# A change to a kernel

A Trainium2 kernel in raw Bass. Each change is traced through the code before it is run; then its result is given, and at the end why.

## The inputs

From the reference program:

~~~python
kernel_name = 'mk_adj_resnorm_d1_adj_r2_e34f85'
_drawn_inputs = setup_inputs
def setup_inputs(seed: int=0):
    np.random.seed(seed)
    _w = jnp.asarray
    def _rec_inputs():
        import jax
        import jax.numpy as jnp
        _gk = jax.random.key(seed)
        x = 7.22e-05 + 1 * jax.random.normal(jax.random.fold_in(_gk, 1), (8, 1024, 256), jnp.float32)
        _a = jax.random.bernoulli(jax.random.fold_in(_gk, 2), 0.00390625, (1024, 1024))
        _a = jnp.logical_or(_a, jnp.swapaxes(_a, -1, -2))
        _a = jnp.logical_or(_a, jnp.eye(1024, dtype=bool))
        _af = _a.astype(jnp.float32)
        _af = _af * jax.random.uniform(jax.random.fold_in(_gk, 3), (1024, 1024), jnp.float32, 0.05, 0.00390622)
        adj = _af
        return (x, adj)
    x, adj = _rec_inputs()
    def _L0_gnn_setup():
        import jax, jax.numpy as jnp
        import numpy as np
        B, N, D, T = (64, 128, 256, 3)
        def _lin(v, W, b):
            return jnp.einsum('...i,oi->...o', v, W) + b
        key = jax.random.key(seed)
        ks = jax.random.split(key, 12)
        s2 = 1.0 / np.sqrt(2 * D)
        s1 = 1.0 / np.sqrt(D)
        return {'x': jax.random.normal(ks[0], (B, N, D), jnp.float32), 'in_mat': jax.random.uniform(ks[1], (N, N), jnp.float32) / N, 'out_mat': jax.random.uniform(ks[2], (N, N), jnp.float32) / N, 'w3_w': jax.random.normal(ks[3], (D, 2 * D), jnp.float32) * s2, 'w3_b': jnp.zeros((D,), jnp.float32), 'u3_w': jax.random.normal(ks[4], (D, D), jnp.float32) * s1, 'u3_b': jnp.zeros((D,), jnp.float32), 'w4_w': jax.random.normal(ks[5], (D, 2 * D), jnp.float32) * s2, 'w4_b': jnp.zeros((D,), jnp.float32), 'w5_w': jax.random.normal(ks[6], (D, 2 * D), jnp.float32) * s2, 'w5_b': jnp.zeros((D,), jnp.float32), 'u5_w': jax.random.normal(ks[7], (D, D), jnp.float32) * s1, 'u5_b': jnp.zeros((D,), jnp.float32)}
    _L0_gnn_all = _L0_gnn_setup()
    _L0_gnn_in = {k: v for k, v in _L0_gnn_all.items() if k in ('w3_w', 'w3_b', 'u3_w', 'u3_b', 'w4_w', 'w4_b', 'w5_w', 'w5_b', 'u5_w', 'u5_b')}
    del _L0_gnn_all
    return {'x': x, 'adj': adj, 'L0_gnn_w3_w': _L0_gnn_in['w3_w'], 'L0_gnn_w3_b': _L0_gnn_in['w3_b'], 'L0_gnn_u3_w': _L0_gnn_in['u3_w'], 'L0_gnn_u3_b': _L0_gnn_in['u3_b'], 'L0_gnn_w4_w': _L0_gnn_in['w4_w'], 'L0_gnn_w4_b': _L0_gnn_in['w4_b'], 'L0_gnn_w5_w': _L0_gnn_in['w5_w'], 'L0_gnn_w5_b': _L0_gnn_in['w5_b'], 'L0_gnn_u5_w': _L0_gnn_in['u5_w'], 'L0_gnn_u5_b': _L0_gnn_in['u5_b']}
def setup_inputs(seed=0):
    import zlib
    import numpy as np
    out = dict(_drawn_inputs(seed))
    spreads = {'L0_gnn_w3_b': (0.0, 0.46),
     'L0_gnn_u3_b': (0.0, 0.407),
     'L0_gnn_w4_b': (0.0, 0.8),
     'L0_gnn_w5_b': (0.0, 0.1),
     'L0_gnn_u5_b': (0.0, 0.1)}
    factors = {'L0_gnn_w3_w': 2.983, 'L0_gnn_w4_w': 7.184}
    for name, (base, spread) in spreads.items():
        noise = np.random.default_rng([zlib.crc32(name.encode()), seed]).standard_normal(out[name].shape)
        drawn = base * np.exp(spread * noise) if base else spread * noise
        out[name] = jnp.asarray(drawn.astype(out[name].dtype))
    for name, factor in factors.items():
        out[name] = (out[name] * factor).astype(out[name].dtype)
    return out
~~~

## The kernel

This version passes the check below. Parts that the changes do not touch are left out, as marked.

~~~python
from contextlib import ExitStack
import concourse.bass as bass
from concourse import mybir
F32 = mybir.dt.float32
F32R = mybir.dt.float32r
ALU = mybir.AluOpType
ACT = mybir.ActivationFunctionType
P = 128
STEPS = 3
EPS = 1e-5
DMA = 16
EXCHANGE = 16 * DMA
FIRST, HOME = 16512, 17920
STREAM, S3, A12, S4 = (0, 0), (0, 1), (1, 0), (1, 1)
# ... lines 15 to 23 stand in the diff
    KT = N // P
    DT = D // P
    CH = 512
    CHUNKS = N // CH
    TAIL = CH // P
    KC = KT // 2
    PAIRS = B // 2
    POS = 2 * STEPS
    assert CHUNKS == 2 and DT == 2 and B % 2 == 0 and N % CH == 0
    with ExitStack() as ctx:
        def sb(name, shape, dt=F32):
            return ctx.enter_context(nc.sbuf_tensor(name, shape, dt))
        def sem(name):
            return ctx.enter_context(nc.semaphore(name))
        ident = sb("ident", [P, P])
        bias_in = sb("bias_in", [P, 5, DT])
        bias = sb("bias", [P, 3, DT])
# ... lines 41 to 54 left out
        with nc.sbuf_tensor("adj_whole", [P, 2, 2, KC, CHUNKS, CH], F32) as adj_whole:
            pass
        adj_ops = sb("adj_ops", [P, 2, 2, KC, CHUNKS, CH], F32R)
        with nc.sbuf_tensor("adjT", [P, KT, CHUNKS, CH], F32) as adjT:
            pass
        adj_sums = sb("adj_sums", [P, KT, CHUNKS, CH], F32R)
        W = ("u3", "w4", "dz", "w5", "u5")
        w_hi = {w: sb(f"{w}T_hi", [P, DT, D], F32R) for w in W}
        w_lo = {w: sb(f"{w}T_lo", [P, DT, D], F32R) for w in W}
        tiles = sb("node_tiles", [P, 5, 2, CH], F32R)
        with nc.sbuf_tensor("weight_rows", [P, 4, 2 * CH], F32) as weight_rows:
            pass
        agg = sb("agg", [P, 2, 2, DT, CH], F32R)
        hT = [sb(f"hT{i}", [P, Q, DT, N // Q]) for i in range(2)]
        rbuf = sb("rbuf", [P, Q, CH])
        h_nodes = sb("h_nodes", [P, Q, DT, KT, SQ])
# ... lines 71 to 86 stand in the diff
            return t.rearrange("p k d -> p (k d)")[:, i * 4 * P:(i + 1) * 4 * P]
        def first_sums(w, low):
            return sums_of(h_nodes[:].rearrange("p i a k d -> p i (a k d)"), w, low)
        def halves_of(t):
            return [t.rearrange("p a b -> p (a b)")[:, i * N:(i + 1) * N] for i in range(2)]
        adj_row = halves_of(rbuf[:]) + halves_of(h_nodes[:].rearrange("p i a k d -> p i (a k d)"))
        adj_row += halves_of(x_res[:]) + halves_of(hT[1][:].rearrange("p r a n -> p r (a n)"))
        w_row = {w: weight_rows[:, i, :].rearrange("p (a i) -> p a i", a=DT) for i, w in enumerate(("w3", "w4", "w5"))}
        w_row["dz"] = w_row["w3"]
        w_row["u3"] = weight_rows[:, 3, 0:CH].rearrange("p (a i) -> p a i", a=DT)
        w_row["u5"] = held[:, 0, :].rearrange("p (a i) -> p a i", a=DT)
# ... lines 98 to 101 left out
        S2_hi, S1_lo = (adj_sums[:, KC:KT, c, :] for c in range(CHUNKS))
        s_adj = [sem(f"adj_row_loaded{j}") for j in range(KT)]
        s_w = sem("weights_loaded")
# ... lines 105 to 110 stand in the diff
        s_sums_in = sem("weight_sums_loaded")
        s_D = sem("sums_of_C_whole")
        s_D_hi = sem("sums_of_C_hi_ready")
        s_D_lo = sem("sums_of_C_lo_ready")
        s_w_whole = sem("weights_kept_whole")
        s_split = sem("split_products_done")
        s_kept = sem("split_products_kept")
        s_whole = sem("split_outputs_whole")
# ... lines 119 to 123 left out
        s_res_free = sem("x_res_free")
# ... lines 125 to 160 left out
        s_S = sem("S_done")
        s_R = sem("R_done")
        s_Z = sem("Z_done")
        s_Va = sem("V_of_aggregate_done")
        s_V = sem("V_done")
        s_prep = sem("exchanged")
# ... lines 167 to 172 left out
        s_T = {m: sem(f"{m}_whole") for m in ("T1", "T2", "T4", "T3")}
        s_C11 = sem("C11_whole")
        s_C12 = sem("C12_whole")
        s_C22 = sem("C22_whole")
        s_C_hi = [[sem(f"C{c}{a}_hi_ready") for a in range(DT)] for c in range(CHUNKS)]
        s_C_lo = [[sem(f"C{c}{a}_lo_ready") for a in range(DT)] for c in range(CHUNKS)]
        s_h_hi = sem("h_hi_ready")
        s_r = sem("r_ready")
        s_rh_hi = sem("rh_hi_ready")
        s_z = sem("z_ready")
# ... lines 183 to 186 left out
        s_rh = sem("rh_ready")
        s_rh_lo = sem("rh_lo_ready")
# ... lines 189 to 205 left out
        def gates(c):
            return rbuf[:, 2 * c:2 * c + 2, :]
# ... lines 208 to 214 left out
        def by_feature(t):
            return t.rearrange("p (k i d) -> p k i d", k=KC, i=Q)
# ... lines 217 to 220 left out
        def rh_part(c, low, last):
            return moving(c, low) if last else agg[:, c, low]
        def wide(ps):
            return ps[:].rearrange("p a n -> p (a n)")
        def home(q, low):
            return adj_ops[:, q[0], low, :, q[1], :]
        def whole_home(q):
            return adj_ops[:, q[0], :, :, q[1], :].bitcast(F32)
        def D_part(m, low):
            return home(S4, low)[:, m - 1, :]
# ... lines 231 to 237 stand in the diff
            return len(KEPT) * (k - 1) + KEPT.index(m) + 1
        def nth_whole(k, m):
# ... lines 240 to 245 stand in the diff
            return slot[j] if j < 4 else slot[2 + j % 2]
        def turned(j, h):
            return wide(adj_slot(j)).rearrange("p (k r q) -> p k r q", r=Q, q=SQ)[:, h * KC:(h + 1) * KC]
        def first_columns(low, j, h):
            return adj_ops[:, h, low].rearrange("p k c (r j q) -> p k (c r) j q", r=2, j=KT)[:, :, :, j]
        def whole_columns(j, h):
            ks = slice(h * KC, (h + 1) * KC)
# ... lines 253 to 260 left out
        def nth(g, c):
            return 2 * g + c + 1
        def nth4(g, c, a):
            return 4 * g + 2 * c + a + 1
# ... lines 265 to 272 left out
        def kind(pos, first, last):
# ... lines 274 to 276 left out
        def _(sp):
# ... lines 278 to 284 left out
            def load_x_res(n):
                sp.dma_start(x_res[:], nat(x, n)).then_inc(s_xres, DMA)
# ... lines 287 to 293 left out
            def exchange_to_features(i_h, blocks, n):
                for half_ in range(2):
                    sp.wait_ge(s_blocks, nth(n, half_))
                    for i in (2 * half_, 2 * half_ + 1):
                        for r in range(Q):
                            sp.dma_start(hT[i_h][i * SQ:(i + 1) * SQ, r, :, :].rearrange("p a n -> p (a n)"),
                                         blocks[r * SQ:(r + 1) * SQ, i, :]).then_inc(s_prep, DMA)
# ... lines 301 to 314 left out
            sp.dma_start(saved[1], whole_home(S4)).then_inc(s_A22, DMA)
            def turn(p, pos, first=False, last=False):
# ... lines 317 to 324 left out
                if pos == 1:
                    sp.wait_ge(s_sums_saved, DMA)
                    sp.wait_ge(s_T["T3"], g)
                    sp.wait_ge(s_op_lo["B22"], g)
# ... lines 329 to 334 stand in the diff
                if fresh and prepare:
                    exchange_to_features(1 - i, x_res[:].rearrange("p (i k) d -> p i (k d)", i=Q), g + 1)
                elif not fresh:
                    exchange_to_nodes(s_blocks, g + 1, s_prep)
                if final and prepare:
                    sp.wait_ge(s_prep, EXCHANGE * (g + 2))
# ... lines 341 to 344 left out
                if first:
                    sp.wait_ge(s_S_lo, 2)
                    sp.dma_start(saved_S4, whole_home(S4)).then_inc(s_S4, DMA)
                    sp.wait_ge(s_sums_lo, len(SPLIT))
# ... lines 349 to 355 stand in the diff
                if pos == POS - 2 and last:
                    for c in range(CHUNKS):
                        for h in range(2):
                            sp.dma_start(last_tiles(c, h), last_rows(x, c, h)).then_inc(s_xin, DMA)
                if pos == POS - 1 and not last:
# ... lines 361 to 372 left out
        def _(pool):
# ... lines 374 to 380 left out
            nc.gpsimd.memset(large_home[:], 0.0).then_inc(s_res_free, 1)
            pool.wait_ge(s_half, 1)
            def rows(m, ks):
# ... lines 384 to 387 left out
                nc.gpsimd.tensor_tensor(shift[:, ks], minus_mean[:, ks], rstd[:, ks], ALU.mult).then_inc(s_shift, 1)
            def normalise_and_store(n):
                rows(n, slice(0, KT))
                pool.wait_ge(s_shift, n + 1)
                for k in range(KT):
                    row = nc.gpsimd.tensor_scalar(x_res[:, k, :], x_res[:, k, :], rstd[:, k:k + 1], shift[:, k:k + 1],
                                                  ALU.mult, ALU.add)
                row.then_inc(s_out, 1)
                pool.wait_ge(s_out, n + 1)
# ... lines 397 to 403 stand in the diff
            for h in range(2):
                ks = slice(TAIL + 2 * h, TAIL + 2 * h + 2)
                pool.wait_ge(s_end_eps, h + 1)
                nc.gpsimd.tensor_tensor(rstd[:, ks], var_eps[:, ks], minus_half[:, ks], ALU.pow).then_inc(s_end_rstd, 1)
        @block.tensor
        def _(pe):
            def product(ps, stationary, moving_, opens=True, closes=True, continues=False, outs=range(DT)):
# ... lines 411 to 418 left out
            def block_product(ps, m, hi, lo, adds=False):
                node = tiles[:, TILE[m]]
                for k in range(KC):
                    cols = slice(k * P, (k + 1) * P)
                    for n, (low, mov) in enumerate(((0, hi), (1, hi), (0, lo))):
                        last = nc.tensor.matmul(ps, node[:, low, cols], mov[:, k, :], start=not adds and k == n == 0,
                                                stop=k == KC - 1 and n == 2, skip_group_check=adds)
                return last
            def quarter(ps, w, m, moving_, opens=True):
                block = {1: (1, 0), 2: (0, 0), 4: (0, 1)}
                total = {5: 0, 6: 1, 7: 2, 3: 3}
                def stationary(low):
# ... lines 431 to 437 stand in the diff
                return last
            def C_parts(c, a):
                return agg[:, c, 0, a, :], agg[:, c, 1, a, :]
            def D_parts(m):
                return D_part(m, 0), D_part(m, 1)
            def S_block(ps, c, a, opens):
                for k in range(DT):
                    for n, (w_, low) in enumerate(((w_hi, 0), (w_lo, 0), (w_hi, 1))):
                        last = nc.tensor.matmul(ps, w_["u3"][:, k, a * P:(a + 1) * P], moving(c, low)[:, k, :],
                                                start=opens and k == n == 0, stop=k == DT - 1 and n == 2,
                                                skip_group_check=True)
                return last
# ... lines 450 to 455 left out
            def half_A(c, h, ks=range(KT)):
                def cols(t):
# ... lines 458 to 521 left out
            def turn(p, pos, first=False, last=False):
                g = POS * p + pos
                prepare = kind(pos, first, last)[2]
                def block_products():
                    pe.wait_ge(s_cand, nth4(g - 1, 0, 0))
# ... lines 527 to 529 left out
                    pe.wait_ge(s_cand, nth4(g - 1, 0, 1))
                    pe.wait_ge(s_op_lo["B21"], g)
                    block_product(Z, "B21", home(A12, 0), home(A12, 1)).then_inc(s_P[2], 1)
                    pe.wait_ge(s_S_lo, 4)
                    pe.wait_ge(s_held1, g)
                    pe.wait_ge(s_op_lo["T2"], g)
                    block_product(X, "T2", S2_hi, S2_lo, adds=True).then_inc(s_P[6], 1)
                    pe.wait_ge(s_cand, nth4(g - 1, 1, 0))
                    pe.wait_ge(s_op_lo["T1"], g)
                    block_product(Y, "T1", S1_hi, S1_lo).then_inc(s_P[5], 1)
# ... lines 540 to 545 left out
                    block_product(Y, "B22", home(S4, 0), home(S4, 1), adds=True).then_inc(s_P[3], 1)
                    pe.wait_ge(s_C22, g)
# ... lines 548 to 550 left out
                def do_first_R(c):
                    pe.wait_ge(s_w_lo, 3)
                    pe.wait_ge(s_bias_in, 1)
                    pe.wait_ge(s_C_lo[c][0], 1)
                    pe.wait_ge(s_C_lo[c][1], 1)
                    product(slot[2 + c], weight("w4"), aggregate(c), closes=False)
                    pe.wait_ge(s_h_lo, nth(g, c))
                    product(slot[2 + c], weight("u3"), halves(moving(c, 0), moving(c, 1)), opens=False
                            ).then_inc(s_R, 1)
                def do_R(c):
                    pe.wait_ge(s_h_lo, nth(g, c))
                    pe.wait_ge(s_step, nth(g - 1, c))
# ... lines 563 to 569 stand in the diff
                    product(slot[2 + c], weight("dz"), aggregate(c), opens=False, continues=True).then_inc(s_Z, 1)
                def V_from_aggregate(c):
                    product(slot[c], weight("w5"), aggregate(c), closes=False).then_inc(s_Va, 1)
                def V_from_h(c):
                    ps = slot[c]
                    for k in range(DT):
                        pe.wait_ge(s_rh_lo, nth4(g, c, k))
                        for a in range(DT):
                            for n, (s, low) in enumerate(((w_hi, 0), (w_lo, 0), (w_hi, 1))):
                                last_ = nc.tensor.matmul(ps[:, a, :], s["u5"][:, k, a * P:(a + 1) * P],
                                                         agg[:, c, low, k, :], start=False,
                                                         stop=k == DT - 1 and n == 2, skip_group_check=splits(pos))
                    last_.then_inc(s_V, 1)
                def last_V_from_h(c):
                    pe.wait_ge(s_rh_lo, nth4(g, c, 1))
                    for a in range(DT):
                        product(slot[c], weight("u5"), halves(moving(c, 0), moving(c, 1)), opens=False, outs=(a,)
                                ).then_inc(s_end_V, 1)
                def split_weights():
                    k = 4 * p + pos
                    pe.wait_ge(s_step, nth(g - 1, 1))
# ... lines 591 to 597 stand in the diff
                    pe.wait_ge(s_h_lo, nth(g, 1))
# ... lines 599 to 636 stand in the diff
                    return
                if first:
                    first_aggregate()
# ... lines 640 to 673 left out
        def _(act):
            def copy(dst, src):
                return nc.scalar.activation(dst, src, ACT.Copy)
            def normalise(m, t, rows):
                act.wait_ge(s_shift, m + 1)
                for k in rows:
                    row = nc.scalar.activation(t[:, k, :], t[:, k, :], ACT.Identity, scale=rstd[:, k:k + 1],
                                               bias=shift[:, k:k + 1])
                row.then_inc(s_out, 1)
            def adj_hi(j):
                for h in range(2):
                    act.wait_ge(s_adjT, 2 * j + h + 1)
                    copy(first_columns(0, j, h), turned(j, h)).then_inc(s_adj_hi, 1)
            def adj_whole(j):
# ... lines 688 to 717 left out
            def turn(p, pos, first=False, last=False):
# ... lines 719 to 722 left out
                def C_hi(c, a, src):
                    copy(agg[:, c, 0, a, :], src).then_inc(s_C_hi[c][a], 1)
                def h_hi(c):
                    copy(like_h(moving(c, 0)), chunk(i, c)).then_inc(s_h_hi, 1)
                def r(c):
# ... lines 728 to 734 left out
                    for a in range(DT):
                        gate = nc.scalar.activation(gates(c)[:, a, :], slot[2 + c][:, a, :], ACT.Sigmoid,
                                                    bias=bias[:, 1, a:a + 1])
                    gate.then_inc(s_r, 1)
                def z(c):
                    act.wait_ge(s_Z, nth(g, c))
                    for a in range(DT):
                        gate = nc.scalar.activation(slot[2 + c][:, a, :], slot[2 + c][:, a, :], ACT.Sigmoid,
                                                    bias=bias[:, 0, a:a + 1])
                    gate.then_inc(s_z, 1)
                def rh_hi(c):
                    act.wait_ge(s_rh, nth(g, c))
                    if prepare:
                        act.wait_ge(s_Va, nth(g, c))
                    else:
                        act.wait_ge(s_S, nth(g - 1, c))
                    for k in range(DT):
                        copy(rh_part(c, 0, not prepare)[:, k, :], gates(c)[:, k, :]).then_inc(s_rh_hi, 1)
# ... lines 753 to 775 left out
                def T1_T2_hi():
                    tile_of_S_free(0)
                    act.wait_ge(s_T["T1"], g + 1)
                    copy(tiles[:, TILE["T1"], 0, :], held_1).then_inc(s_op_hi["T1"], 1)
                    act.wait_ge(s_T["T2"], g + 1)
                    copy(tiles[:, TILE["T2"], 0, :], held_2).then_inc(s_op_hi["T2"], 1)
# ... lines 782 to 801 left out
                def S4_S1_hi():
                    act.wait_ge(s_A22, DMA)
                    act.wait_ge(s_S_f, 4)
                    copy(home(S4, 0), S4_f).then_inc(s_S_hi, 1)
                    act.wait_ge(s_S_lo, 1)
                    copy(S1_hi, S1_f).then_inc(s_S_hi, 1)
                def S2_hi_():
                    act.wait_ge(s_S_lo, 2)
                    copy(S2_hi, S2_f).then_inc(s_S_hi, 1)
                def half():
                    act.wait_ge(s_P[1], g)
                    act.wait_ge(s_op_lo["T1"], g)
                    act.wait_ge(s_T["T2"], g)
                    copy(held_1, X).then_inc(s_held1, 1)
                    act.wait_ge(s_T["T4"], g)
                    copy(tiles[:, TILE["T4"], 0, :], held_5).then_inc(s_op_hi["T4"], 1)
                    act.wait_ge(s_P[2], g)
                    act.wait_ge(s_T["T3"], g)
                    copy(tiles[:, TILE["T3"], 0, :], held_2).then_inc(s_op_hi["T3"], 1)
                    act.wait_ge(s_P[6], g)
                    act.wait_ge(s_op_lo["T3"], g)
                    copy(held_2, X).then_inc(s_held2, 1)
                    if pos in (0, 1):
                        act.wait_ge(s_prep, EXCHANGE * (g + 1))
# ... lines 826 to 833 left out
                    copy(held_5, Y).then_inc(s_held5, 1)
# ... lines 835 to 841 left out
                    act.wait_ge(s_C22, g)
# ... lines 843 to 847 left out
                    C_hi(0, 1, Y)
                    act.wait_ge(s_P[4], g)
                    C_hi(1, 0, X)
                def D_hi(m):
                    copy(D_part(m, 0), D_whole(m)).then_inc(s_D_hi, 1)
                def split_hi():
# ... lines 854 to 906 stand in the diff
                            candidate(c, a).then_inc(s_cand, 1)
                if first:
                    first_half()
# ... lines 910 to 932 left out
                if prepare:
                    z(1)
                    rh_hi(1)
                    if first:
                        for k, w in enumerate(SPLIT):
                            act.wait_ge(s_sums, 4 * k + 4)
                            copy(first_sums(w, 0).bitcast(F32R), first_sums(w, 1)).then_inc(s_sums_hi, 1)
                    for c in range(CHUNKS):
                        act.wait_ge(s_V, nth(g, c))
# ... lines 942 to 956 left out
        def _(dve):
            def lo(dst, src, hi):
                return nc.vector.tensor_tensor(dst, src, hi.bitcast(F32), ALU.subtract)
            def add(dst, one, other):
                return nc.vector.tensor_tensor(dst, one, other, ALU.add)
# ... lines 962 to 1004 left out
            def weight_sums(k, whole):
                dve.wait_ge(s_w_whole, k + 1)
                A11, A12, A21, A22 = (whole[:, it, ot * P:(ot + 1) * P] for ot in range(DT) for it in (1, 0))
                S1_w, S2_w, S3_w, S4_w = (first_sums(SPLIT[k], 1)[:, i * P:(i + 1) * P] for i in range(4))
# ... lines 1009 to 1014 left out
            def weight_sums_lo(k):
                dve.wait_ge(s_sums_hi, k + 1)
                low = first_sums(SPLIT[k], 1)
# ... lines 1018 to 1042 left out
            def last_kept():
# ... lines 1044 to 1048 left out
                sub(h, h, like_h(gates(1))).then_inc(s_end_kept, 1)
            def update_last(c):
                i = 1
                for a in range(DT):
# ... lines 1053 to 1055 left out
                    if c == 0:
                        sub(cand, cand, hT[i][:, 2 * c:2 * c + 2, a, :]).then_inc(s_end_diff, 1)
                        dve.wait_ge(s_z, nth(POS * PAIRS - 1, c))
                        dve.wait_ge(s_end_diff, nth(c, a))
                    nc.vector.tensor_tensor(cand, cand, slot[2 + c][:, a, :], ALU.mult).then_inc(s_end_step, 1)
# ... lines 1061 to 1063 left out
            def last_residual(c):
                ps = slot[2 - 2 * c]
                for h in range(2):
                    rows = x_in[:, c * TAIL + 2 * h:c * TAIL + 2 * h + 2, :].rearrange("p k d -> p (k d)")
                    dve.wait_ge(s_end_T, nth(c, h))
                    add(rows, rows, ps[:, h, :]).then_inc(s_res, 1)
                dve.wait_ge(s_res, DT * (B - 1) + nth(c, 1))
            def residual(n):
                dve.wait_ge(s_xres, DMA * (n + 1))
                dve.wait_ge(s_fin, EXCHANGE * (n + 1))
                for a in range(DT):
                    add(features(x_res, a), features(x_res, a), exchanged(a)).then_inc(s_res, 1)
# ... lines 1076 to 1078 left out
            def variances(m, rows, stats_before):
                ks = slice(rows[0], rows[-1] + 1)
                dve.wait_ge(s_stat, stats_before + len(rows))
                add(mean2[:, ks], stats[:, ks, 1], stats[:, ks, 4]).then_inc(s_halves, 1)
                sub(dev[:, ks], stats[:, ks, 1], stats[:, ks, 4]).then_inc(s_halves, 1)
                add(sum_sq[:, ks], stats[:, ks, 2], stats[:, ks, 5]).then_inc(s_halves, 1)
                dve.wait_ge(s_halves, 3 * m + 3)
                nc.vector.tensor_scalar(minus_mean[:, ks], mean2[:, ks], -0.5, None, ALU.mult).then_inc(s_mean, 1)
                nc.vector.scalar_tensor_tensor(sq_dev[:, ks], dev[:, ks], 0.25, dev[:, ks], ALU.mult,
                                               ALU.mult).then_inc(s_sq, 1)
                dve.wait_ge(s_sq, m + 1)
                nc.vector.scalar_tensor_tensor(var_eps[:, ks], sum_sq[:, ks], 1.0 / D, sq_dev[:, ks], ALU.mult,
                                               ALU.add).then_inc(s_var0, 1)
                dve.wait_ge(s_var0, m + 1)
                nc.vector.tensor_scalar(var_eps[:, ks], var_eps[:, ks], EPS, None, ALU.add).then_inc(s_var, 1)
            def turn(p, pos, first=False, last=False):
                g = POS * p + pos
                i = pos % 2
# ... lines 1097 to 1103 stand in the diff
                    lo(like_h(moving(c, 1)), chunk(i, c), like_h(moving(c, 0))).then_inc(s_h_lo, 1)
                def late_lo(m, whole):
                    dve.wait_ge(s_op_hi[m], g)
                    lo(tiles[:, TILE[m], 1, :], whole, tiles[:, TILE[m], 0, :]).then_inc(s_op_lo[m], 1)
                def blocks_of_next_x():
                    dve.wait_ge(s_xin, DMA * (2 * p + (2 if pos == 0 else 3)))
                    if not first:
                        dve.wait_ge(s_res_free, n + 1)
                    blocks = x_res[:].rearrange("p (i k) d -> p i (k d)", i=Q)
                    blocks_of_x(0, blocks)
                    blocks_of_x(1, blocks)
                def first_half():
                    C_lo(0, 0, slot[0][:, 0, :])
                    C_lo(0, 1, slot[0][:, 1, :])
                    weight_lo(2, 3, ("u5",))
                    dve.wait_ge(s_bias_in, 1)
                    for k, (a, b) in enumerate(((0, 1), (2, 1), (3, 4))):
                        add(bias[:, k, :], bias_in[:, a, :], bias_in[:, b, :]).then_inc(s_bias, 1)
# ... lines 1122 to 1131 left out
                def S4_lo():
                    dve.wait_ge(s_S_hi, 2)
                    lo(home(S4, 1), S4_f, home(S4, 0)).then_inc(s_S_lo, 1)
# ... lines 1135 to 1140 left out
                def half():
                    dve.wait_ge(s_prep, EXCHANGE * (g + 1))
# ... lines 1143 to 1152 left out
                    add(Z, Z, held_1).then_inc(s_C11, 1)
# ... lines 1154 to 1160 left out
                    add(held_5, X, held_5).then_inc(s_C22, 1)
# ... lines 1162 to 1174 left out
                def sums_of_nodes():
                    if fresh:
                        dve.wait_ge(s_xin, DMA * (2 * p + (2 if pos == 0 else 3)))
                    else:
                        dve.wait_ge(s_prep, EXCHANGE * (g + 2))
                    sub(by_feature(held_1), natural(0, 1, fresh), natural(0, 0, fresh)).then_inc(s_T["T1"], 1)
                    dve.wait_ge(s_T["T1"], g + 1)
                    sub(by_feature(held_2), natural(1, 1, fresh), by_feature(held_1)).then_inc(s_T["T2"], 1)
                    dve.wait_ge(s_T["T2"], g + 1)
                    sub(by_feature(held_5), natural(1, 0, fresh), by_feature(held_2)).then_inc(s_T["T4"], 1)
                def node_operand_lo(m, whole):
                    dve.wait_ge(s_op_hi[m], g + 1)
                    lo(operand(m, 1), whole, operand(m, 0)).then_inc(s_op_lo[m], 1)
# ... lines 1188 to 1191 left out
                def T3_sum():
                    dve.wait_ge(s_op_lo["T2"], g + 1)
                    sub(by_feature(held_2), natural(1, 1, fresh), natural(0, 1, fresh)).then_inc(s_T["T3"], 1)
# ... lines 1195 to 1198 left out
                def rh(c):
                    dve.wait_ge(s_r, nth(g, c))
                    nc.vector.tensor_tensor(like_h(gates(c)), like_h(gates(c)), chunk(i, c), ALU.mult).then_inc(s_rh, 1)
                def rh_lo(c):
                    for k in range(DT):
                        dve.wait_ge(s_rh_hi, nth4(g, c, k))
                        lo(rh_part(c, 1, not prepare)[:, k, :], gates(c)[:, k, :], rh_part(c, 0, not prepare)[:, k, :]
                           ).then_inc(s_rh_lo, 1)
# ... lines 1207 to 1209 left out
                def split_turn():
                    k = 4 * p + pos
                    dve.wait_ge(s_C12, g)
                    sub(D_whole(1), Y, held_5).then_inc(s_D, 1)
# ... lines 1214 to 1216 left out
                    h_lo(1)
                    C_lo(1, 0, X)
                    dve.wait_ge(s_D, 4 * k - 2)
# ... lines 1220 to 1248 stand in the diff
                    blocks_of_next_x()
                    rh(0)
                    S4_lo()
                    sums_of_nodes()
                    rh(1)
                    S1_lo_()
                    rh_lo(0)
                    node_operand_lo("B11", natural(0, 0, fresh))
# ... lines 1257 to 1342 left out
~~~

## The check

Each version is built for the chip and then run in the instruction-level simulator with its race detector on. The run must end, and the outputs must be finite and agree with the reference within bounds. A version can fail by a data race, a semaphore race, a deadlock, NaN or inf, wrong values, a read of memory that it has not written, or a refusal by the build. The simulator fills memory that was never written with NaN and refuses most reads of bytes that still belong to an earlier tile.

## Change 1, to the kernel above

~~~diff
--- before.py
+++ after.py
@@ -15,9 +15,9 @@
 TILE = {"B11": 0, "T4": 0, "B21": 1, "T3": 1, "T2": 2, "T1": 3, "B22": 4}
 MOVING = ((2, 3), (1, 4))
 SPLIT = ("w4", "w5")
-DONE = ("R1", "V1", "R5", "R6", "V5", "V6")
-KEPT = ("R1", "R5", "V1", "R6", "V5", "R7", "V6", "V7")
-WHOLE = ("RY", "RW", "VY", "VW")
+DONE = ("R1", "Z1", "R5", "R6", "Z5", "Z6", "V5", "Z7", "V1", "V6", "V2")
+KEPT = ("R1", "Z1", "R5", "r10", "R6", "Z5", "Z6", "V5", "r00", "R7", "Z7", "V1", "V6", "V7")
+WHOLE = ("Z11", "RY", "RW", "Z5", "VY", "VW", "Z0", "Z1")
 def gnn_program(nc, x, adj, w3_w, w3_b, u3_w, u3_b, w4_w, w4_b, w5_w, w5_b, u5_w, u5_b, out):
     B, N, D = x.shape
     Q, SQ = 4, 32
@@ -71,16 +71,23 @@
         with nc.sbuf_tensor("weight_sums", [P, KT, D], F32R) as weight_sums_in:
             pass
         x_in = sb("x_in", [P, KT, D])
+        with nc.sbuf_tensor("dz_sums", [P, KT, D], F32R) as dz_sums_in:
+            pass
         x_res = sb("x_res", [P, KT, D])
         held = sb("held", [P, 3, CH])
         saved = [nc.dram_tensor(f"saved_{q}", [P, 2, KC, CH], F32, kind="Internal").ap() for q in ("A11", "A22")]
         saved_S4 = nc.dram_tensor("saved_S4", [P, 2, KC, CH], F32, kind="Internal").ap()
+        saved_dz = nc.dram_tensor("saved_dz", [P, 2 * CH], F32, kind="Internal").ap()
         saved_sums = nc.dram_tensor("saved_sums", [P, KT * D], F32, kind="Internal").ap()
         slot = [ctx.enter_context(nc.psum_tensor(f"slot{i}", [P, DT, CH], F32)) for i in range(4)]
         X, Z, Y = slot[0][:, 0, :], slot[0][:, 1, :], slot[1][:, 0, :]
         RY, RW, RZ, RX = (slot[2 + c][:, a, :] for c in range(CHUNKS) for a in range(DT))
         VY, VW, VZ, VX = (slot[c][:, a, :] for c in range(CHUNKS) for a in range(DT))
         kept_R6, kept_R7 = (rbuf[:, i, :] for i in (1, 3))
+        dz_part = [x_res[:].rearrange("p k d -> p (k d)")[:, i * CH:(i + 1) * CH] for i in range(4)]
+        dz_sums = [dz_sums_in[:].rearrange("p k d -> p (k d)")[:, i * CH:(i + 1) * CH] for i in range(2)]
+        kept_Z1 = kept_Z5 = dz_part[2]
+        kept_Z6 = dz_part[3]
         held_1, held_2, held_5 = (held[:, i, :] for i in range(3))
         def sums_of(t, w, low):
             i = 2 * SPLIT.index(w) + low
@@ -105,6 +112,9 @@
         s_b = sem("biases_loaded")
         s_S4 = sem("S4_saved_or_loaded")
         s_sums = sem("weight_sums_ready")
+        s_dz = sem("dz_sums_made")
+        s_dz_saved = sem("dz_sums_saved")
+        s_dz_in = sem("dz_sums_loaded")
         s_sums_hi = sem("weight_sums_hi_ready")
         s_sums_lo = sem("weight_sums_lo_ready")
         s_sums_saved = sem("weight_sums_saved")
@@ -231,7 +241,9 @@
         def D_whole(m):
             return adj_whole[:, S4[0], 1, m - 1, S4[1], :]
         def kept_V(low):
-            return adj_whole[:, S4[0], low, 0, S4[1], :]
+            return adj_whole[:, S4[0], 1 - low, low, S4[1], :]
+        def kept_Z7():
+            return adj_whole[:, S4[0], 0, 0, S4[1], :]
         def nth_split(k, m):
             return len(DONE) * (k - 1) + DONE.index(m) + 1
         def nth_kept(k, m):
@@ -240,6 +252,8 @@
             return len(WHOLE) * (k - 1) + WHOLE.index(m) + 1
         def nth_D(k, m):
             return 4 * k - 4 + m
+        def nth_C(p, pos, c, a):
+            return 2 * p + 1 + (pos > 0) if (c, a) == (0, 1) else POS * p + pos + 1
         def splits(pos):
             return 0 < pos < POS - 1
         def adj_slot(j):
@@ -329,6 +343,7 @@
                     sp.dma_start(weight_sums_in[:].rearrange("p k d -> p (k d)").bitcast(F32), saved_sums).then_inc(s_sums_in, DMA)
                 if not prepare:
                     sp.wait_ge(s_res_free, n + 1)
+                    sp.wait_ge(s_whole, nth_whole(4 * p + POS - 2, "Z1"))
                     load_x_res(n)
                 if final:
                     exchange_to_nodes(s_fblocks, n, s_fin)
@@ -349,7 +364,7 @@
                     sp.dma_start(saved_sums, h_nodes[:].rearrange("p i a k d -> p (i a k d)")).then_inc(s_sums_saved, DMA)
                 if splits(pos):
                     sp.wait_ge(s_Va, nth(g, 1))
-                    sp.wait_ge(s_whole, nth_whole(4 * p + pos, "VW"))
+                    sp.wait_ge(s_whole, nth_whole(4 * p + pos, "Z1"))
                     sp.dma_start(whole_home(S4), saved_S4).then_inc(s_S4, DMA)
                 if pos == POS - 2 and not last:
                     load_x_in(2 * p + 2)
@@ -397,7 +412,34 @@
                 pool.dma_start(out[n, :, :].rearrange("(k p) d -> p k d", p=P), x_res[:]).then_inc(s_stored, DMA)
                 if n < B - 2:
                     pool.wait_ge(s_stored, DMA * (n + 1))
+                    if n % 2:
+                        pool.dma_start(x_res[:].rearrange("p k d -> p (k d)")[:, 0:2 * CH], saved_dz).then_inc(s_dz_in, DMA)
                     nc.gpsimd.memset(large_home[:], 0.0).then_inc(s_res_free, 1)
+            def sums_of_dz():
+                pool.wait_ge(s_prep, 2 * EXCHANGE)
+                pool.wait_ge(s_C22, 1)
+                whole, total = dz_part[3], dz_part[1]
+                nc.gpsimd.tensor_tensor(whole, w_hi["dz"][:].rearrange("p a o -> p (a o)").bitcast(F32),
+                                        w_lo["dz"][:].rearrange("p a o -> p (a o)").bitcast(F32), ALU.add
+                                        ).then_inc(s_dz, 1)
+                blocks = whole.rearrange("p (a o) -> p a o", a=DT)
+                A11, A12, A21, A22 = (blocks[:, it, ot * P:(ot + 1) * P] for ot in range(DT) for it in (1, 0))
+                S1_w, S2_w, S3_w, S4_w = (total[:, i * P:(i + 1) * P] for i in range(4))
+                pool.wait_ge(s_dz, 1)
+                nc.gpsimd.tensor_tensor(S1_w, A21, A22, ALU.add).then_inc(s_dz, 1)
+                nc.gpsimd.tensor_tensor(S3_w, A11, A21, ALU.subtract).then_inc(s_dz, 1)
+                pool.wait_ge(s_dz, 3)
+                nc.gpsimd.tensor_tensor(S2_w, S1_w, A11, ALU.subtract).then_inc(s_dz, 1)
+                pool.wait_ge(s_dz, 4)
+                nc.gpsimd.tensor_tensor(S4_w, A12, S2_w, ALU.subtract).then_inc(s_dz, 1)
+                pool.wait_ge(s_dz, 5)
+                nc.gpsimd.tensor_scalar(dz_sums[0], total, 1.0, None, ALU.mult).then_inc(s_dz, 1)
+                pool.wait_ge(s_dz, 6)
+                nc.gpsimd.tensor_tensor(dz_sums[1], total, dz_sums[0].bitcast(F32), ALU.subtract).then_inc(s_dz, 1)
+                pool.wait_ge(s_dz, 7)
+                pool.dma_start(saved_dz, x_res[:].rearrange("p k d -> p (k d)")[:, 0:2 * CH]).then_inc(s_dz_saved, DMA)
+                pool.wait_ge(s_dz_saved, DMA)
+            sums_of_dz()
             for n in range(B - 1):
                 normalise_and_store(n)
             rows(B - 1, slice(0, TAIL))
@@ -431,7 +473,8 @@
                     if m in block:
                         a, o = block[m]
                         return (w_hi[w], w_lo[w])[low][:, a, o * P:(o + 1) * P]
-                    return sums_of(weight_sums_in[:], w, low)[:, total[m] * P:(total[m] + 1) * P]
+                    cols = slice(total[m] * P, (total[m] + 1) * P)
+                    return dz_sums[low][:, cols] if w == "dz" else sums_of(weight_sums_in[:], w, low)[:, cols]
                 for n, (low, mov) in enumerate(((0, 0), (1, 0), (0, 1))):
                     last = nc.tensor.matmul(ps, stationary(low), moving_[mov], start=opens and n == 0, stop=n == 2,
                                             skip_group_check=True)
@@ -563,7 +606,7 @@
                     product(slot[2 + c], weight("u3"), halves(moving(c, 0), moving(c, 1)), closes=False
                             ).then_inc(s_S, 1)
                     pe.wait_ge(s_C_lo[c][0], g + 1)
-                    pe.wait_ge(s_C_lo[c][1], g + 1)
+                    pe.wait_ge(s_C_lo[c][1], nth_C(p, pos, c, 1))
                     product(slot[2 + c], weight("w4"), aggregate(c), opens=False).then_inc(s_R, 1)
                 def do_Z(c):
                     pe.wait_ge(s_r, nth(g, c))
@@ -591,7 +634,7 @@
                     pe.wait_ge(s_C_lo[1][1], g + 1)
                     quarter(RX, "w4", 1, C_parts(1, 1)).then_inc(s_split, 1)
                     pe.wait_ge(s_cand, nth4(g - 1, 1, 1))
-                    quarter(VX, "w5", 1, C_parts(1, 1)).then_inc(s_split, 1)
+                    quarter(VX, "dz", 1, C_parts(1, 1)).then_inc(s_split, 1)
                     pe.wait_ge(s_sums_in, DMA * (p + 1))
                     pe.wait_ge(s_D_lo, nth_D(k, 1))
                     quarter(RY, "w4", 5, D_parts(1)).then_inc(s_split, 1)
@@ -599,38 +642,61 @@
                     pe.wait_ge(s_kept, nth_kept(k, "R1"))
                     S_block(RZ, 1, 0, False)
                     pe.wait_ge(s_C_lo[1][0], g + 1)
-                    quarter(RZ, "w4", 2, C_parts(1, 0), opens=False)
+                    quarter(RZ, "w4", 2, C_parts(1, 0), opens=False).then_inc(s_S, 1)
                     pe.wait_ge(s_kept, nth_kept(k, "R5"))
                     S_block(RY, 0, 0, False)
-                    S_block(RW, 0, 1, False).then_inc(s_S, 1)
+                    S_block(RW, 0, 1, False)
                     pe.wait_ge(s_C_lo[0][0], g + 1)
                     quarter(RY, "w4", 3, C_parts(0, 0), opens=False)
                     pe.wait_ge(s_D_lo, nth_D(k, 2))
                     quarter(RX, "w4", 6, D_parts(2), opens=False).then_inc(s_split, 1)
+                    pe.wait_ge(s_dz, 7)
+                    if p:
+                        pe.wait_ge(s_dz_in, DMA * p)
+                    quarter(VZ, "dz", 5, D_parts(1)).then_inc(s_split, 1)
+                    pe.wait_ge(s_kept, nth_kept(k, "Z1"))
+                    quarter(VX, "dz", 6, D_parts(2), opens=False).then_inc(s_split, 1)
                     pe.wait_ge(s_D, 4 * k)
                     quarter(VY, "w5", 5, D_parts(1)).then_inc(s_split, 1)
-                    pe.wait_ge(s_kept, nth_kept(k, "V1"))
-                    quarter(VZ, "w5", 2, C_parts(1, 0), opens=False)
                     pe.wait_ge(s_kept, nth_kept(k, "R6"))
                     pe.wait_ge(s_D_lo, nth_D(k, 3))
                     quarter(RX, "w4", 7, D_parts(3), opens=False).then_inc(s_R, 1)
+                    pe.wait_ge(s_kept, nth_kept(k, "Z6"))
+                    quarter(VX, "dz", 7, D_parts(3), opens=False).then_inc(s_split, 1)
                     pe.wait_ge(s_kept, nth_kept(k, "V5"))
                     quarter(VY, "w5", 3, C_parts(0, 0), opens=False)
-                    quarter(VX, "w5", 6, D_parts(2), opens=False).then_inc(s_split, 1)
+                    pe.wait_ge(s_kept, nth_kept(k, "r00"))
+                    quarter(RY, "dz", 3, C_parts(0, 0), opens=False).then_inc(s_Z, 1)
                     pe.wait_ge(s_kept, nth_kept(k, "R7"))
                     S_block(RX, 1, 1, False).then_inc(s_S, 1)
+                    pe.wait_ge(s_kept, nth_kept(k, "Z7"))
+                    quarter(VX, "w5", 1, C_parts(1, 1)).then_inc(s_split, 1)
                     pe.wait_ge(s_D_lo, nth_D(k, 4))
                     quarter(RX, "w4", 4, D_parts(4), opens=False).then_inc(s_R, 1)
+                    pe.wait_ge(s_whole, nth_whole(k, "Z11"))
+                    quarter(RZ, "dz", 2, C_parts(1, 0), opens=False)
+                    pe.wait_ge(s_kept, nth_kept(k, "V1"))
+                    quarter(VX, "w5", 6, D_parts(2), opens=False).then_inc(s_split, 1)
+                    quarter(VZ, "w5", 2, C_parts(1, 0), opens=False).then_inc(s_split, 1)
+                    pe.wait_ge(s_r, nth(g, 1))
+                    quarter(RX, "dz", 4, D_parts(4), opens=False).then_inc(s_Z, 1)
                     pe.wait_ge(s_kept, nth_kept(k, "V6"))
                     quarter(VX, "w5", 7, D_parts(3), opens=False).then_inc(s_Va, 1)
-                    do_Z(0)
+                    pe.wait_ge(s_whole, nth_whole(k, "VY"))
+                    pe.wait_ge(s_rh_lo, nth4(g, 0, 1))
+                    V_block(0, 0)
                     pe.wait_ge(s_kept, nth_kept(k, "V7"))
                     quarter(VX, "w5", 4, D_parts(4), opens=False).then_inc(s_Va, 1)
-                    do_Z(1)
-                    pe.wait_ge(s_whole, nth_whole(k, "VY"))
                     pe.wait_ge(s_whole, nth_whole(k, "VW"))
-                    V_from_h(0)
+                    V_block(0, 1).then_inc(s_V, 1)
                     V_from_h(1)
+                def V_block(c, a):
+                    for k in range(DT):
+                        for n, (w_, low) in enumerate(((w_hi, 0), (w_lo, 0), (w_hi, 1))):
+                            last_ = nc.tensor.matmul(slot[c][:, a, :], w_["u5"][:, k, a * P:(a + 1) * P],
+                                                     agg[:, c, low, k, :], start=False, stop=k == DT - 1 and n == 2,
+                                                     skip_group_check=True)
+                    return last_
                 if splits(pos):
                     block_products()
                     split_weights()
@@ -854,53 +920,74 @@
                     k = 4 * p + pos
                     act.wait_ge(s_D, 4 * k - 3)
                     D_hi(1)
-                    C_hi(0, 1, Y)
                     act.wait_ge(s_P[4], g)
                     C_hi(1, 0, X)
                     act.wait_ge(s_split, nth_split(k, "R1"))
                     copy(RZ, RX).then_inc(s_kept, 1)
                     act.wait_ge(s_D, 4 * k - 2)
                     D_hi(2)
+                    act.wait_ge(s_dz, 5)
+                    act.wait_ge(s_res_free, n + 1)
+                    act.wait_ge(s_split, nth_split(k, "Z1"))
+                    copy(kept_Z1, VX).then_inc(s_kept, 1)
                     act.wait_ge(s_split, nth_split(k, "R5"))
                     copy(RW, RY).then_inc(s_kept, 1)
                     act.wait_ge(s_D, 4 * k)
                     D_hi(3)
                     D_hi(4)
-                    act.wait_ge(s_split, nth_split(k, "V1"))
-                    act.wait_ge(s_C_lo[0][1], g + 1)
-                    copy(VZ, VX).then_inc(s_kept, 1)
                 def split_gates():
                     k = 4 * p + pos
                     def r_of(c, a):
                         return nc.scalar.activation(gates(c)[:, a, :], slot[2 + c][:, a, :], ACT.Sigmoid,
                                                     bias=bias[:, 1, a:a + 1])
+                    def z_of(c):
+                        for a in range(DT):
+                            gate = nc.scalar.activation(slot[2 + c][:, a, :], slot[2 + c][:, a, :], ACT.Sigmoid,
+                                                        bias=bias[:, 0, a:a + 1])
+                        gate.then_inc(s_z, 1)
+                    def rh_hi_of(c):
+                        for a in range(DT):
+                            copy(rh_part(c, 0, False)[:, a, :], gates(c)[:, a, :]).then_inc(s_rh_hi, 1)
                     B11_hi()
                     act.wait_ge(s_prep, EXCHANGE * (g + 2))
+                    act.wait_ge(s_S, nth(g, 0))
+                    r_of(1, 0).then_inc(s_kept, 1)
+                    T1_T2_hi()
                     act.wait_ge(s_split, nth_split(k, "R6"))
                     copy(kept_R6, RX).then_inc(s_kept, 1)
+                    act.wait_ge(s_split, nth_split(k, "Z5"))
+                    act.wait_ge(s_whole, nth_whole(k, "Z11"))
+                    copy(kept_Z5, VZ).then_inc(s_kept, 1)
+                    act.wait_ge(s_split, nth_split(k, "Z6"))
+                    copy(kept_Z6, VX).then_inc(s_kept, 1)
                     act.wait_ge(s_split, nth_split(k, "V5"))
                     copy(VW, VY).then_inc(s_kept, 1)
                     act.wait_ge(s_whole, nth_whole(k, "RY"))
-                    r_of(0, 0)
+                    r_of(0, 0).then_inc(s_kept, 1)
                     act.wait_ge(s_R, nth(g, 0))
                     copy(kept_R7, RX).then_inc(s_kept, 1)
+                    act.wait_ge(s_split, nth_split(k, "Z7"))
+                    copy(kept_Z7(), VX).then_inc(s_kept, 1)
+                    act.wait_ge(s_whole, nth_whole(k, "RW"))
+                    r_of(0, 1).then_inc(s_r, 1)
+                    act.wait_ge(s_split, nth_split(k, "V1"))
+                    copy(VZ, VX).then_inc(s_kept, 1)
+                    act.wait_ge(s_Z, nth(g, 0))
+                    act.wait_ge(s_rh, nth(g, 0))
+                    rh_hi_of(0)
+                    act.wait_ge(s_R, nth(g, 1))
+                    r_of(1, 1).then_inc(s_r, 1)
                     act.wait_ge(s_split, nth_split(k, "V6"))
                     copy(kept_V(0), VX).then_inc(s_kept, 1)
-                    act.wait_ge(s_whole, nth_whole(k, "RW"))
-                    r_of(0, 1).then_inc(s_r, 1)
-                    act.wait_ge(s_R, nth(g, 1))
-                    r_of(1, 0)
-                    r_of(1, 1).then_inc(s_r, 1)
                     act.wait_ge(s_Va, nth(g, 0))
                     copy(kept_V(1), VX).then_inc(s_kept, 1)
-                    T1_T2_hi()
-                    act.wait_ge(s_Z, nth(g, 0))
-                    rh_hi(0)
-                    z(0)
+                    act.wait_ge(s_rh, nth(g, 1))
+                    rh_hi_of(1)
                     B21_B22_hi()
-                    act.wait_ge(s_Z, nth(g, 1))
-                    rh_hi(1)
-                    z(1)
+                    act.wait_ge(s_whole, nth_whole(k, "Z0"))
+                    z_of(0)
+                    act.wait_ge(s_whole, nth_whole(k, "Z1"))
+                    z_of(1)
                     for c in range(CHUNKS):
                         act.wait_ge(s_V, nth(g, c))
                         for a in range(DT):
@@ -1097,7 +1184,7 @@
                 final, fresh, prepare = kind(pos, first, last)
                 n = 2 * p - 1 if pos == 0 else 2 * p
                 def C_lo(c, a, src):
-                    dve.wait_ge(s_C_hi[c][a], g + 1)
+                    dve.wait_ge(s_C_hi[c][a], nth_C(p, pos, c, a))
                     lo(agg[:, c, 1, a, :], src, agg[:, c, 0, a, :]).then_inc(s_C_lo[c][a], 1)
                 def h_lo(c):
                     dve.wait_ge(s_h_hi, nth(g, c))
@@ -1220,29 +1307,38 @@
                     sub(D_whole(4), X, D_whole(2)).then_inc(s_D, 1)
                     sub(D_whole(3), D_whole(2), held_5).then_inc(s_D, 1)
                     D_lo(2)
-                    C_lo(0, 1, Y)
                     dve.wait_ge(s_D, 4 * k)
                     D_lo(3)
                     D_lo(4)
                     sums_of_nodes()
                     node_operand_lo("B11", natural(0, 0, fresh))
+                    dve.wait_ge(s_kept, nth_kept(k, "r10"))
+                    add(RZ, RZ, kept_Z1).then_inc(s_whole, 1)
+                    node_operand_lo("T1", by_feature(held_1))
+                    node_operand_lo("T2", by_feature(held_2))
                     dve.wait_ge(s_kept, nth_kept(k, "R6"))
                     add(RY, RY, kept_R6).then_inc(s_whole, 1)
+                    T3_sum()
                     dve.wait_ge(s_kept, nth_kept(k, "R7"))
                     add(RW, RW, kept_R7).then_inc(s_whole, 1)
+                    rh(0)
+                    dve.wait_ge(s_Z, nth(g, 0))
+                    add(RY, RY, kept_Z5)
+                    add(RW, RW, kept_Z5).then_inc(s_whole, 1)
+                    rh_lo(0)
                     dve.wait_ge(s_kept, nth_kept(k, "V6"))
                     add(VY, VY, kept_V(0)).then_inc(s_whole, 1)
-                    rh(0)
+                    rh(1)
                     dve.wait_ge(s_kept, nth_kept(k, "V7"))
                     add(VW, VW, kept_V(1)).then_inc(s_whole, 1)
-                    rh(1)
-                    node_operand_lo("T1", by_feature(held_1))
-                    node_operand_lo("T2", by_feature(held_2))
-                    T3_sum()
-                    rh_lo(0)
+                    rh_lo(1)
+                    dve.wait_ge(s_whole, nth_whole(k, "Z5"))
+                    add(RY, RY, kept_Z6)
+                    add(RW, RW, kept_Z7()).then_inc(s_whole, 1)
+                    dve.wait_ge(s_Z, nth(g, 1))
+                    add(RX, RX, kept_Z7()).then_inc(s_whole, 1)
                     node_operand_lo("B21", natural(1, 0, fresh))
                     node_operand_lo("B22", natural(1, 1, fresh))
-                    rh_lo(1)
                     update(g, i, 0)
                 if first:
                     first_half()
~~~

### Trace

1. Hunks in order.
- Lists: DONE grows to 11 names, KEPT to 14, WHOLE to 8.
- Buffers: `dz_sums_in` overlays `x_res`. `dz_part[0..3]` are its 512-column quarters. `saved_dz` is in DRAM. Z1 and Z5 share part 2, and Z6 has part 3.
- Semaphores `s_dz`, `s_dz_saved`, `s_dz_in` are new. `kept_V` moves, `kept_Z7` and `nth_C` are new.
- SP: `x_res` load and S4 reload now wait for whole "Z1".
- Pool: `sums_of_dz` at the start, and a reload of `saved_dz` after each odd n.
- PE: `quarter` serves "dz". `split_weights` is reordered, the first `s_S` increment moves to RZ, and `V_block` is new.
- ACT: `C_hi(0, 1, Y)` goes, r10 is early, `T1_T2_hi` moves up, and there is a new wait on `s_S`.
- DVE: `C_lo(0, 1, Y)` goes, the Z adds come in, and the rh order changes.

2. Do the lists match the issue order? PE increments `s_split` after RX w4 1, VX dz 1, RY w4 5, RX w4 6, VZ dz 5, VX dz 6, VY w5 5, VX dz 7, VX w5 1, VX w5 6, VZ w5 2: R1, Z1, R5, R6, Z5, Z6, V5, Z7, V1, V6, V2, eleven, equal to DONE. ACT keeps R1, Z1, R5, r10, R6, Z5, Z6, V5, r00, R7, Z7, V1, V6, V7: fourteen. DVE makes Z11, RY, RW, Z5, VY, VW, Z0, Z1: eight. All agree.

3. Is the arithmetic of Z right? VX holds P1, then P1+P6, then P1+P6+P7. RZ gets kept Z1 and dz 2. RY gets dz 3, Z5 and Z6. RW gets Z5 and Z7. RX gets dz 4 and Z7. These are the same four combinations that R uses. Pool forms S1=A21+A22, S3=A11-A21, S2=S1-A11, S4=A12-S2 in columns 0, 2, 1, 3, which match `total = {5: 0, 6: 1, 7: 2, 3: 3}`. The values hold.

4. PSUM banks: each `slot[i][:, a, :]` is 512 fp32, one 2 KiB bank, so a start in VX cannot clear RZ's bits. The Trainium skill's PSUM page says that VectorE writes leave the bits alone and that a matmul without the first flag adds where a bit is set. RZ's bits were set by its S_block and w4 products, so adding dz 2 after DVE's add is sound.

5. Pool's new operands are SBUF tensors, legal for it. `pool.wait_ge(s_dz, 1)`, 3, 4, 5, 6, 7 separate its dependent steps. `total` and `dz_sums[1]` are the same bytes, read and written element by element. ACT overwrites parts 2 and 3 only after `act.wait_ge(s_dz, 5)`, when `whole` has been read for the last time. PE waits for 7.

6. Does `x_res` clash with the pair loop? In split turns n = 2p, and `s_res_free` ≥ 2p+1 covers the initial memset and graphs 0 to 2p-1. The reload after n = 1, 3, 5 gives `s_dz_in` 16, 32, 48 for p = 1, 2, 3, matching `DMA * p`. It fills parts 0 and 1 only, while ACT writes part 2, so no bytes overlap.

7. `nth_C`: chunk (0,1) is now made at pos 0 and pos 5 only. The counts 2p+1 and 2p+2 fit: p=0 gives 1 and 2, p=3 gives 7 and 8.

8. agg and the kept buffers: `rh_hi_of(0)` follows `s_Z` nth(g,0), posted by RY dz 3, after every read of C_parts(0,0). `rh_hi_of(1)` follows `s_Va` nth(g,0), which comes after VZ w5 2 and RZ dz 2 on PE. `kept_Z7` covers D1 hi, last read by VY w5 5, ahead of Z7. `kept_V(0)` covers D1 lo and `kept_V(1)` covers D2 hi, last read by V6. Matmuls complete in order, so each overwrite comes after the read.

9. The new wait `act.wait_ge(s_S, nth(g, 0))` stands before `r_of(1, 0)`. With `return 2 * g + c + 1`, turn g asks for 2g+1. How many increments has `s_S` had by then? The printed increments of `s_S` are in `do_R` and in `split_weights`, two a turn each. Turn 0 uses `do_first_R`, whose only increment is `).then_inc(s_R, 1)`: it starts with w4 and ends with u3 posting R, never `s_S`. `do_R` cannot serve turn 0, since it waits for `s_step` of turn g-1 and accumulates in the other order.

10. A cross-check on that lag is the last-turn branch of `rh_hi`, which waits `act.wait_ge(s_S, nth(g - 1, c))` before overwriting `moving(c)` with rh. The tiles that must be free there are those that this turn's S product reads. At g=23 it asks for 45 and 46. Twenty-three turns of two increments give exactly 46. So `s_S` runs one turn behind, and turn g posts nth(g-1, c). Some first-turn PE lines are left out, so an increment there is not excluded, but the printed wait would then name a finished turn.

11. Run turn 1 (p=0, pos=1, k=1). `s_S` is 0 on entry. PE passes R1, Z1, R5, then `quarter(RZ, "w4", 2, ...)` makes `s_S` 1. ACT passes `split_hi`: `s_dz` reaches 5 since `s_C22` is 1 and `s_prep` is 32*16=512; `s_res_free` is 1; R1, Z1, R5 are kept. `B11_hi` and the exchange pass. Then ACT waits for `s_S` ≥ 3. The only other increment of the turn is after S_block(RX), behind `pe.wait_ge(s_kept, nth_kept(k, "R7"))`, a copy that ACT makes after r10. Even that would give just 2.

12. What else stops? PE stands at `nth_kept(k, "R6")`, 5, with `s_kept` at 3. DVE stands at "r10", value 4. Pool waits on the final outputs and SP on whole "Z1". No queue can move ACT.

13. Is there a second fault behind it? `T1_T2_hi` now comes right after r10 and writes tiles 3 and 2, which are `MOVING[0]`, read by S_block(RY, 0, 0) and S_block(RW, 0, 1). The early `s_S` increment now precedes those blocks. The body of `tile_of_S_free` is left out; if it waits on that first `s_S` count, the copies race with PE. This lies after the blocked wait.

14. Weighing: the forecast is a hang in turn 1, on every schedule, because ACT asks for 3 where at most 1 can be reached. Should turn 0 post `s_S` in an unseen line, the tile reuse of step 13 becomes the likeliest failure. The Z arithmetic, the dz sums and the list orders held up.

Verdict before the run: it deadlocks (chance of passing: 12 in 100).

### Result

The version read memory that it had not written, or went out of bounds.

~~~text
RuntimeError: Attempt to read data for sbuf tensor x_res (id: 46) accessed memory that's potentially conflicting with
  - dz_sums (line 74, 
~~~

## Trying a fix

The message, cut after "line 74,", names a read through `x_res` of bytes held by `dz_sums`, the name given to `dz_sums_in`. Pool writes columns 0 to 511 and 512 to 1023 through `dz_sums`; after `s_dz` 7 the added `pool.dma_start(saved_dz, ...)` reads these 1024 through `x_res`. The reload has the mirrored slip: it writes through `x_res`, and PE reads through `dz_sums`. Both transfers need the `dz_sums_in` view.

Steps 9 to 13 likely follow: turn 1 asks `s_S` for 3 while RZ brings it to 1, and that increment precedes the reads of tiles 2 and 3. A named `s_split` entry, R2, can signal RZ whatever `s_S` holds; `s_S` belongs after `S_block(RW, 0, 1, False)`.

~~~diff
--- before.py
+++ after.py
@@ -16,5 +16,5 @@
 MOVING = ((2, 3), (1, 4))
 SPLIT = ("w4", "w5")
-DONE = ("R1", "Z1", "R5", "R6", "Z5", "Z6", "V5", "Z7", "V1", "V6", "V2")
+DONE = ("R1", "Z1", "R5", "R2", "R6", "Z5", "Z6", "V5", "Z7", "V1", "V6", "V2")
 KEPT = ("R1", "Z1", "R5", "r10", "R6", "Z5", "Z6", "V5", "r00", "R7", "Z7", "V1", "V6", "V7")
 WHOLE = ("Z11", "RY", "RW", "Z5", "VY", "VW", "Z0", "Z1")
@@ -414,5 +414,5 @@
                     pool.wait_ge(s_stored, DMA * (n + 1))
                     if n % 2:
-                        pool.dma_start(x_res[:].rearrange("p k d -> p (k d)")[:, 0:2 * CH], saved_dz).then_inc(s_dz_in, DMA)
+                        pool.dma_start(dz_sums_in[:].rearrange("p k d -> p (k d)")[:, 0:2 * CH].bitcast(F32), saved_dz).then_inc(s_dz_in, DMA)
                     nc.gpsimd.memset(large_home[:], 0.0).then_inc(s_res_free, 1)
             def sums_of_dz():
@@ -438,5 +438,5 @@
                 nc.gpsimd.tensor_tensor(dz_sums[1], total, dz_sums[0].bitcast(F32), ALU.subtract).then_inc(s_dz, 1)
                 pool.wait_ge(s_dz, 7)
-                pool.dma_start(saved_dz, x_res[:].rearrange("p k d -> p (k d)")[:, 0:2 * CH]).then_inc(s_dz_saved, DMA)
+                pool.dma_start(saved_dz, dz_sums_in[:].rearrange("p k d -> p (k d)")[:, 0:2 * CH].bitcast(F32)).then_inc(s_dz_saved, DMA)
                 pool.wait_ge(s_dz_saved, DMA)
             sums_of_dz()
@@ -643,8 +643,8 @@
                     S_block(RZ, 1, 0, False)
                     pe.wait_ge(s_C_lo[1][0], g + 1)
-                    quarter(RZ, "w4", 2, C_parts(1, 0), opens=False).then_inc(s_S, 1)
+                    quarter(RZ, "w4", 2, C_parts(1, 0), opens=False).then_inc(s_split, 1)
                     pe.wait_ge(s_kept, nth_kept(k, "R5"))
                     S_block(RY, 0, 0, False)
-                    S_block(RW, 0, 1, False)
+                    S_block(RW, 0, 1, False).then_inc(s_S, 1)
                     pe.wait_ge(s_C_lo[0][0], g + 1)
                     quarter(RY, "w4", 3, C_parts(0, 0), opens=False)
@@ -951,5 +951,5 @@
                     B11_hi()
                     act.wait_ge(s_prep, EXCHANGE * (g + 2))
-                    act.wait_ge(s_S, nth(g, 0))
+                    act.wait_ge(s_split, nth_split(k, "R2"))
                     r_of(1, 0).then_inc(s_kept, 1)
                     T1_T2_hi()
~~~

Saving and reloading now name the tensor through which the bytes are written and read, so ownership agrees in every pair. `s_split` gains a twelfth increment between R5 and R6, the place of R2 in `DONE`, so r10 waits for RZ alone. `s_S` still rises twice a split turn, after the chunk 0 reads. The risk lies in left-out waits, above all `tile_of_S_free`, and in hazards of the reordered turn that the early stop hid. Chance of passing: 66 in 100.

The patched version failed with a data race.

~~~text
RaceCondition: Single-core race (core 0)
WRITE(x_res) without proper synchronization with prior op READ(dz_sums) that updates dz_sums_saved to 16, but this WRITE only waited on dz_sums_saved >= 0. The prior op is SDMA packets on SWDGE queue 0 (qPoolDynamic) engines 0,1,2,3,4,5,6,7,8,9,10,11,12,13,14,15 (#5 on engine 0).
Prior Instruction I-620 :  PL DMACopy wait:S[dz_sums_made]>=7 out=[dt.float32@saved_dz_set:[[1024, 128], [1, 1024]]] in=[dt.float32@dz_sums_set:[[2048, 128], [1, 1024]]] queue=qPoolDynamic mode=Copy oob_is_err=True cce_op=AluOpType.bypass single_packet=False ant_dge_precooked=False  update:S[dz_sums_saved]+=16
Current Instruction I-9087 : DVE StreamTranspose wait:S[x_res_free]>=R[DVE_tmp_9084] out=[dt.float32@x_res_set:[[2048, 128], [1, 512]]] in=[dt.float32@x_in_set:[[2048, 128], [128, 2], [256, 8], [1, 32]]] 
~~~

### A second try, on top of the first

The first fault is gone: I-620 now reads through `dz_sums`. A race that it hid shows instead.

I-620, Pool's save, reads 1024 columns per partition and will raise `s_dz_saved` by 16. I-9087 is a DVE transpose from `x_in` into 512 columns of `x_res`, issued in `blocks_of_next_x`. In turn 5 of pair 0, n = 0, so its wait asks `s_res_free` for 1. Pool's initial memset posts that 1 before the added `sums_of_dz()` call, so it does not cover the save; only Pool waits for `s_dz_saved`. PE's `s_dz` 7 precedes the save as well.

DVE needs `s_dz_saved` ≥ 16 before writing the blocks. Moving the memset's increment would also work, but would alter every `s_res_free` waiter.

~~~diff
--- before.py
+++ after.py
@@ -1197,4 +1197,5 @@
                     if not first:
                         dve.wait_ge(s_res_free, n + 1)
+                        dve.wait_ge(s_dz_saved, DMA)
                     blocks = x_res[:].rearrange("p (i k) d -> p i (k d)", i=Q)
                     blocks_of_x(0, blocks)
~~~

The one save raises `s_dz_saved` to 16, so the new wait orders its reads before DVE's blocks and holds at once in later pairs. Turn 0 skips it, and Pool's save needs only turn 1's `s_C22`, so no cycle arises. The loads and exchanges into features that follow the blocks inherit the order. Reloads are covered by PE's `s_dz_in` wait ahead of `s_Z`. Left-out lines may still hide another race or a wrong count. Chance of passing: 77 in 100.

The patched version passed the check.

The run confirms both transfers' names and the added order (the patched version was not run on a chip). The `s_S` hunks, a guess at left-out lines, were not tested alone; they take back the early increment. The second try's "would alter every `s_res_free` waiter" is false: counts above 1 follow `sums_of_dz()` anyway. Its forecast's "needs only turn 1's `s_C22`" omits `s_prep` 512. DVE's wait cures the race.

## Why change 1 failed

Two rules decide the case. The check's text gives the first: most reads through one tensor's name are refused while their bytes were last written under another's. Before the change no second tensor lay over `x_res` in the printed lines. The naming repair leaves the bytes moved the same; a chip has only addresses, and the save already waits for its writes: by the Trainium skill's GPSIMD page, a write completes when its data has landed. To the names only the checker objects.

The second rule is order: a write may not overtake an earlier read of the same bytes on another queue. A count posted before that read says nothing of it. Until the change, the first count of `s_res_free` had no such read behind it on Pool. This hazard does not rest on names: the save's DMA packets and DVE's write had no semaphore between them.

The trace in hindsight. Step 5 reached the place. It wrote that `total` and `dz_sums[1]` "are the same bytes", then went on without asking which name owns them at the next read, two lines down. Step 6 likewise traced the reload by address only. The passing kernel showed the safe form: `weight_sums_in` is loaded under its own name through `.bitcast(F32)`.

Step 6 also let `s_res_free` ≥ 2p+1 stand for p = 0, where it counts the initial memset alone. It never asked what holds DVE's next blocks back from the save.

Step 12's "Pool waits on the final outputs" skips what comes first. Step 14's hang was therefore the wrong forecast of this run: to run `sums_of_dz` Pool needs `s_prep` 512 and `s_C22` 1, both granted in step 11, so it meets the refused save whatever ACT does.

The hang of steps 9 to 11 was not seen in a run. Its counts follow if turn 0 posts no `s_S`. The patched version replaces that wait before `r_of(1, 0)` and drops step 13's early `s_S` increment, so its pass does not settle either.

In step 8, "last read by V6" fits D2 hi alone: D1 lo is last read by V5. Step 12 also puts SP on whole "Z1", but SP's wait for `s_Va` nth(g, 1) stands before that one, and PE, held at "R6", cannot meet it.

To carry over. When a change lays a second tensor over a live one, list each write and read of the shared bytes with the name it uses, saves and reloads by DMA included. In this check most reads through one of the names, after a write through the other, are refused even if ordered. Then ask of each later write what orders it after those reads; a count posted before the read does not.
